# A change to a kernel

A Trainium2 kernel in Tile. Each change is traced through the code before it is run; then its result is given, and at the end why.

## The inputs

The reference program's inputs, by name, type and shape:

~~~text
L0_attn_hidden_states: float32 [8, 256, 256]
L0_attn_Wq: float32 [256, 256]
L0_attn_Wk: float32 [64, 256]
L0_attn_Wv: float32 [64, 256]
L0_attn_Wo: float32 [256, 256]
L0_ffn_gate_w: float32 [16, 256]
L0_ffn_expert_bias: float32 [16]
L0_ffn_w1: float32 [16, 256, 176]
L0_ffn_w2: float32 [16, 176, 256]
L0_ffn_w3: float32 [16, 256, 176]
L0_ffn_sw1: float32 [256, 352]
L0_ffn_sw2: float32 [352, 256]
L0_ffn_sw3: float32 [256, 352]
L0_c: float32 [8, 256]
L0_wmod: float32 [256, 1536]
~~~

## The kernel

This version passes the check below.

~~~python
import math
from contextlib import ExitStack
import concourse.bass as bass
import concourse.tile as tile
from concourse import mybir
from concourse.masks import make_identity
from concourse._compat import with_exitstack
F32 = mybir.dt.float32
AF = mybir.ActivationFunctionType
ALU = mybir.AluOpType
AX = mybir.AxisListType
PSUM = bass.MemoryType.PSUM
P = 128
B, S, HID = 8, 256, 256
NT = S // P
NK = HID // P
H, KV, D = 8, 2, 32
REP = H // KV
NH = H + 2 * KV
SW = 64
SCALAR = 256.0
QK_EPS = 1e-6
LN_EPS = 1e-5
SOFTCAP = 30.0
E, INTER, NSH = 16, 176, 2
TOPK, G, TOPK_G = 4, 4, 2
EG = E // G
NE = E + NSH
FF = NE * INTER
NFC = (FF + P - 1) // P
GRP = 4
NGRP = (NFC + GRP - 1) // GRP
@with_exitstack
def kernel_body(
    ctx: ExitStack,
    tc: tile.TileContext,
    x_in: bass.AP,
    wqkvT: bass.AP,
    woT: bass.AP,
    gate_wT: bass.AP,
    expert_bias: bass.AP,
    w1: bass.AP,
    w2: bass.AP,
    w3: bass.AP,
    sw1: bass.AP,
    sw2: bass.AP,
    sw3: bass.AP,
    c_in: bass.AP,
    wmod: bass.AP,
    rope: bass.AP,
    out: bass.AP,
):
    nc = tc.nc
    const = ctx.enter_context(tc.tile_pool(name="const", bufs=1))
    keep = ctx.enter_context(tc.tile_pool(name="keep", bufs=B))
    c_sb = const.tile([B, HID], F32)
    nc.sync.dma_start(out=c_sb, in_=c_in)
    xs = []
    for b in range(B):
        xs.append(keep.tile([P, NT, HID], F32, tag="x", name=f"x_{b}"))
    def load_x(b):
        nc.sync.dma_start(out=xs[b], in_=x_in[b].rearrange("(t p) d -> p t d", p=P))
    load_x(0)
    mctx = ctx.enter_context(ExitStack())
    mp = mctx.enter_context(tc.tile_pool(name="modw", bufs=1))
    mps = mctx.enter_context(tc.tile_pool(name="modps", bufs=2, space=PSUM))
    wmod_sb = mp.tile([P, NK, 6 * HID], F32)
    nc.sync.dma_start(out=wmod_sb, in_=wmod.rearrange("(k p) n -> p k n", p=P))
    wqkv_sb = const.tile([P, NK, NH * D], F32)
    nc.sync.dma_start(out=wqkv_sb, in_=wqkvT.rearrange("(k p) n -> p k n", p=P))
    rope_sb = const.tile([P, NT, 2, D], F32)
    nc.sync.dma_start(out=rope_sb, in_=rope.rearrange("(t p) a d -> p t a d", p=P))
    load_x(1)
    wo_sb = const.tile([P, NK, HID], F32)
    nc.sync.dma_start(out=wo_sb, in_=woT.rearrange("(k p) n -> p k n", p=P))
    gw_sb = const.tile([P, NK, E], F32)
    nc.sync.dma_start(out=gw_sb, in_=gate_wT.rearrange("(k p) n -> p k n", p=P))
    bias_sb = const.tile([P, E], F32)
    nc.sync.dma_start(
        out=bias_sb,
        in_=expert_bias.rearrange("(o e) -> o e", o=1).to_broadcast([P, E]),
    )
    for b in range(2, B):
        load_x(b)
    w13_sb = const.tile([P, NK, NE, 2 * INTER], F32)
    w2_sb = const.tile([P, NFC, HID], F32)
    for e0 in range(0, E, EG):
        for half, w in enumerate((w1, w3)):
            for k in range(NK):
                nc.sync.dma_start(
                    out=w13_sb[:, k, e0 : e0 + EG, half * INTER : (half + 1) * INTER],
                    in_=w[e0 : e0 + EG, k * P : (k + 1) * P, :].rearrange("e p h -> p e h"),
                )
    for half, w in enumerate((sw1, sw3)):
        for k in range(NK):
            nc.sync.dma_start(
                out=w13_sb[:, k, E:NE, half * INTER : (half + 1) * INTER],
                in_=w[k * P : (k + 1) * P, :].rearrange("p (s h) -> p s h", s=NSH),
            )
    n_routed = E * INTER // P
    n_shared = NSH * INTER // P
    tail = NSH * INTER - n_shared * P
    w2_rows = w2.rearrange("e h d -> (e h) d")
    for c0 in range(0, n_routed, n_routed // 2):
        c1 = c0 + n_routed // 2
        nc.sync.dma_start(
            out=w2_sb[:, c0:c1, :],
            in_=w2_rows[c0 * P : c1 * P, :].rearrange("(c p) d -> p c d", p=P),
        )
    nc.sync.dma_start(
        out=w2_sb[:, n_routed : n_routed + n_shared, :],
        in_=sw2[0 : n_shared * P, :].rearrange("(c p) d -> p c d", p=P),
    )
    nc.sync.dma_start(out=w2_sb[:tail, NFC - 1, :], in_=sw2[n_shared * P :, :])
    ident = const.tile([P, P], F32)
    make_identity(nc, ident)
    nhalf = const.tile([P, NT * NH], F32)
    nc.gpsimd.memset(nhalf, -0.5)
    cap = const.tile([P, S + P], F32)
    nc.gpsimd.memset(cap, 1.0)
    nc.gpsimd.affine_select(
        out=cap[:, 0:S], in_=cap[:, 0:S], compare_op=ALU.is_ge, fill=-1.0,
        base=0, pattern=[[1, S]], channel_multiplier=-1,
    )
    nc.gpsimd.affine_select(
        out=cap[:, 0:S], in_=cap[:, 0:S], compare_op=ALU.is_ge, fill=-1.0,
        base=SW - 1, pattern=[[-1, S]], channel_multiplier=1,
    )
    nc.gpsimd.tensor_copy(cap[:, S : S + P], cap[:, 0:P])
    pmask = const.tile([P, P], F32)
    nc.gpsimd.memset(pmask, -1.0)
    nc.scalar.activation(pmask, pmask, AF.Exp, scale=SOFTCAP)
    lowG = const.tile([P, G, G], F32)
    lowE = const.tile([P, E, E], F32)
    for low, n in ((lowG, G), (lowE, E)):
        nc.gpsimd.memset(low, 1.0)
        nc.gpsimd.affine_select(
            out=low, in_=low, compare_op=ALU.is_gt, fill=0.0,
            base=0, pattern=[[1, n], [-1, n]], channel_multiplier=0,
        )
    pick = const.tile([B, B, P], F32)
    nc.vector.tensor_copy(pick, ident[0:B, 0:B].unsqueeze(2).to_broadcast([B, B, P]))
    gates = const.tile([B, 2, HID], F32)
    modT = const.tile([P, 4, NK, B], F32)
    mod_sb = mp.tile([B, 6, HID], F32)
    sig = mp.tile([B, HID], F32)
    nc.scalar.activation(sig, c_sb, AF.Exp, scale=-1.0)
    nc.vector.tensor_scalar(sig, sig, 1.0, None, ALU.add)
    nc.vector.reciprocal(sig, sig)
    sc = mp.tile([B, HID], F32)
    nc.vector.tensor_tensor(sc, c_sb, sig, ALU.mult)
    pt = mps.tile([P, NK, B], F32, tag="pt", name="scT_ps")
    for k in range(NK):
        nc.tensor.transpose(pt[:, k, :], sc[:, k * P : (k + 1) * P], ident[:B, :B])
    scT = mp.tile([P, NK, B], F32)
    nc.vector.tensor_copy(scT, pt)
    mod_flat = mod_sb.rearrange("p a d -> p (a d)")
    for n in range(3):
        pm = mps.tile([B, 512], F32, tag="pm", name=f"mod_ps_{n}")
        for k in range(NK):
            nc.tensor.matmul(
                out=pm,
                lhsT=scT[:, k, :],
                rhs=wmod_sb[:, k, n * 512 : (n + 1) * 512],
                start=(k == 0),
                stop=(k == NK - 1),
            )
        nc.vector.tensor_copy(mod_flat[:, n * 512 : (n + 1) * 512], pm)
    for a in (1, 4):
        nc.vector.tensor_scalar(mod_sb[:, a, :], mod_sb[:, a, :], 1.0, None, ALU.add)
    pt2 = mps.tile([P, 4, NK, B], F32, tag="pt", name="modT_ps")
    for i, a in enumerate((0, 1, 3, 4)):
        for k in range(NK):
            nc.tensor.transpose(
                pt2[:, i, k, :], mod_sb[:, a, k * P : (k + 1) * P], ident[:B, :B]
            )
    nc.vector.tensor_copy(modT, pt2)
    for i, a in enumerate((2, 5)):
        g = mod_sb[:, a, :]
        sgn = mp.tile([B, HID], F32, tag="sgn", name=f"sgn_{i}")
        nc.vector.tensor_scalar(sgn, g, 0.0, 2.0, ALU.is_ge, ALU.mult)
        mag = mp.tile([B, HID], F32, tag="mag", name=f"mag_{i}")
        nc.vector.scalar_tensor_tensor(mag, g, -1.0, g, ALU.mult, ALU.max)
        nc.vector.tensor_scalar(mag, mag, 0.25, None, ALU.max)
        nc.vector.scalar_tensor_tensor(gates[:, i, :], sgn, -1.0, mag, ALU.add, ALU.mult)
    mctx.close()
    gbs, h2Ts, cws = [], [], []
    with ExitStack() as actx:
        wk = actx.enter_context(tc.tile_pool(name="wk", bufs=2))
        prob = actx.enter_context(tc.tile_pool(name="prob", bufs=3))
        ps_m = actx.enter_context(tc.tile_pool(name="ps_m", bufs=3, space=PSUM))
        ps_s = actx.enter_context(tc.tile_pool(name="ps_s", bufs=2, space=PSUM))
        ps_o = actx.enter_context(tc.tile_pool(name="ps_o", bufs=1, space=PSUM))
        def misc(name):
            return ps_m.tile([P, 512], F32, tag="mm", name=name)
        def layernorm(src, name):
            st = wk.tile([P, NT, 6], F32, tag="ln_st", name=f"st_{name}")
            mv = wk.tile([P, NT, 2], F32, tag="ln_mv", name=f"mv_{name}")
            for t in range(NT):
                nc.vector.bn_stats(st[:, t, :], src[:, t, :])
                nc.vector.bn_aggr(mv[:, t, :], st[:, t, :])
            rs = wk.tile([P, NT, 1], F32, tag="ln_rs", name=f"rs_{name}")
            nc.vector.tensor_scalar(rs, mv[:, :, 1:2], LN_EPS, None, ALU.add)
            nc.gpsimd.tensor_tensor(rs[:, :, 0], rs[:, :, 0], nhalf[:, 0:NT], ALU.pow)
            xn = wk.tile([P, NT, HID], F32, tag="xn", name=f"xn_{name}")
            for t in range(NT):
                nc.vector.tensor_scalar(
                    xn[:, t, :], src[:, t, :], mv[:, t, 0:1], rs[:, t, :],
                    ALU.subtract, ALU.mult,
                )
            return xn
        def transposed(src, name):
            pt = misc(f"pt_{name}").rearrange("p (k s) -> p k s", k=NK)
            for k in range(NK):
                for t in range(NT):
                    nc.tensor.transpose(
                        pt[:, k, t * P : (t + 1) * P], src[:, t, k * P : (k + 1) * P], ident
                    )
            return pt
        def modulate(dst, pt, i, b):
            nc.vector.tensor_scalar(
                dst[:, 0, :], pt[:, 0, :], modT[:, i + 1, 0, b : b + 1],
                modT[:, i, 0, b : b + 1], ALU.mult, ALU.add,
            )
            nc.scalar.activation(
                dst[:, 1, :], pt[:, 1, :], AF.Identity,
                bias=modT[:, i, 1, b : b + 1], scale=modT[:, i + 1, 1, b : b + 1],
            )
        st1, st2, st3 = {}, {}, {}
        def qkv_stage(b):
            xn = layernorm(xs[b], f"a{b}")
            pt = transposed(xn, f"a{b}")
            hT = wk.tile([P, NK, S], F32, tag="hT", name=f"hT_{b}")
            modulate(hT, pt, 0, b)
            raw = wk.tile([P, NT, H + KV, D], F32, tag="raw", name=f"raw_{b}")
            r = wk.tile([P, NT, NH, D], F32, tag="r", name=f"r_{b}")
            for t in range(NT):
                pq = misc(f"pq_{b}_{t}")
                for k in range(NK):
                    nc.tensor.matmul(
                        out=pq[:, 0 : NH * D],
                        lhsT=hT[:, k, t * P : (t + 1) * P],
                        rhs=wqkv_sb[:, k, :],
                        start=(k == 0),
                        stop=(k == NK - 1),
                    )
                pqh = pq[:, 0 : NH * D].rearrange("p (h d) -> p h d", d=D)
                nc.scalar.copy(raw[:, t], pqh[:, 0 : H + KV, :])
                nc.scalar.copy(r[:, t, H + KV : NH, :], pqh[:, H + KV : NH, :])
            rot = wk.tile([P, NT, H + KV, D], F32, tag="scr", name=f"rot_{b}")
            hd = D // 2
            for t in range(NT):
                shape = [P, H + KV, D]
                nc.gpsimd.tensor_tensor(
                    r[:, t, 0 : H + KV, :], raw[:, t],
                    rope_sb[:, t, 0, :].unsqueeze(1).to_broadcast(shape), ALU.mult,
                )
            for lo, hi in ((0, hd), (hd, 0)):
                nc.vector.tensor_tensor(
                    rot[:, :, :, lo : lo + hd], raw[:, :, :, hi : hi + hd],
                    rope_sb[:, :, 1, lo : lo + hd].unsqueeze(2)
                    .to_broadcast([P, NT, H + KV, hd]),
                    ALU.mult,
                )
            nc.vector.tensor_tensor(
                r[:, :, 0 : H + KV, :], r[:, :, 0 : H + KV, :], rot, ALU.add
            )
            rf = r.rearrange("p t h d -> p (t h) d")
            n = NT * NH
            mean = wk.tile([P, n], F32, tag="mean", name=f"mean_{b}")
            nc.vector.tensor_reduce(mean, rf, AX.X, ALU.add)
            nc.vector.tensor_scalar(mean, mean, 1.0 / D, None, ALU.mult)
            nc.vector.tensor_tensor(
                rf, rf, mean.unsqueeze(2).to_broadcast([P, n, D]), ALU.subtract
            )
            sq = wk.tile([P, n, D], F32, tag="scr", name=f"sq_{b}")
            nc.scalar.activation(sq, rf, AF.Square)
            rstd = wk.tile([P, NT, NH], F32, tag="rstd", name=f"rstd_{b}")
            rstdf = rstd.rearrange("p t h -> p (t h)")
            nc.vector.tensor_reduce(rstdf, sq, AX.X, ALU.add)
            nc.vector.tensor_scalar(rstdf, rstdf, 1.0 / D, QK_EPS, ALU.mult, ALU.add)
            nc.gpsimd.tensor_tensor(rstdf, rstdf, nhalf, ALU.pow)
            qn = wk.tile([P, NT, H, D], F32, tag="qn", name=f"qn_{b}")
            nc.vector.tensor_tensor(
                qn, r[:, :, 0:H, :],
                rstd[:, :, 0:H].unsqueeze(3).to_broadcast([P, NT, H, D]), ALU.mult,
            )
            kn = wk.tile([P, NT, KV, REP, D], F32, tag="kn", name=f"kn_{b}")
            for t in range(NT):
                shape = [P, KV, REP, D]
                nc.gpsimd.tensor_tensor(
                    kn[:, t],
                    r[:, t, H : H + KV, :].unsqueeze(2).to_broadcast(shape),
                    rstd[:, t, H : H + KV].unsqueeze(2).unsqueeze(3).to_broadcast(shape),
                    ALU.mult,
                )
            va = wk.tile([P, NT, KV, D + 1], F32, tag="va", name=f"va_{b}", bufs=3)
            nc.gpsimd.memset(va[:, :, :, D : D + 1], 1.0)
            nc.vector.tensor_tensor(
                va[:, :, :, 0:D], r[:, :, H + KV : NH, :],
                rstd[:, :, H + KV : NH].unsqueeze(3).to_broadcast([P, NT, KV, D]), ALU.mult,
            )
            st1[b] = (qn, kn, va)
        def qk_transpose_stage(b):
            qn, kn, va = st1.pop(b)
            qT = wk.tile([P, NK, S], F32, tag="qT", name=f"qT_{b}")
            kT = wk.tile([P, KV, S], F32, tag="kT", name=f"kT_{b}")
            pt = transposed(qn.rearrange("p t h d -> p t (h d)"), f"q{b}")
            nc.scalar.copy(qT, pt)
            pt = transposed(kn.rearrange("p t g r d -> p t (g r d)"), f"k{b}")
            nc.vector.tensor_copy(kT, pt)
            st2[b] = (qT, kT, va)
        def attention_stage(b):
            qT, kT, va = st2.pop(b)
            at = wk.tile([P, NT, H, D], F32, tag="at", name=f"at_{b}")
            scale = SCALAR / math.sqrt(D) / SOFTCAP
            probs, outs = {}, {}
            def scores(pr):
                c = 2 * pr // REP
                ps = ps_s.tile([P, 2, 512], F32, tag="sc", name=f"sc_{b}_{pr}")
                for j in range(2):
                    r0 = ((2 * pr + j) % REP) * D
                    rows = slice(r0, r0 + D)
                    nc.tensor.matmul(
                        out=ps[:, j, 0:S], lhsT=kT[rows, c, 0:P], rhs=qT[rows, c, :],
                        start=True, stop=True,
                    )
                    nc.tensor.matmul(
                        out=ps[:, j, S : S + P], lhsT=kT[rows, c, P:S], rhs=qT[rows, c, P:S],
                        start=True, stop=True,
                    )
                th = prob.tile([P, 2, S + P], F32, tag="th", name=f"th_{b}_{pr}")
                nc.scalar.activation(th, ps[:, :, 0 : S + P], AF.Tanh, scale=scale)
                nc.vector.tensor_tensor(
                    th, th, cap.unsqueeze(1).to_broadcast([P, 2, S + P]), ALU.min
                )
                nc.scalar.activation(th, th, AF.Exp, scale=SOFTCAP)
                probs[pr] = th
            def values(pr):
                pe = probs.pop(pr)
                c = 2 * pr // REP
                if c not in outs:
                    outs[c] = ps_o.tile([P, NT, REP, 64], F32, tag="o", name=f"o_{b}_{c}")
                po = outs[c]
                for j in range(2):
                    i = (2 * pr + j) % REP
                    for t, blocks in enumerate(
                        (
                            (pe[:, j, 0:P], pmask),
                            (pe[:, j, P:S], pe[:, j, S : S + P]),
                        )
                    ):
                        for kb, lhsT in enumerate(blocks):
                            nc.tensor.matmul(
                                out=po[:, t, i, 0 : D + 1], lhsT=lhsT, rhs=va[:, kb, c, :],
                                start=(kb == 0), stop=(kb == NT - 1),
                            )
                if (2 * pr + 2) % REP == 0:
                    rec = wk.tile([P, NT, REP], F32, tag="rec", name=f"rec_{b}_{c}")
                    nc.vector.reciprocal(rec, po[:, :, :, D])
                    nc.vector.tensor_tensor(
                        at[:, :, c * REP : (c + 1) * REP, :], po[:, :, :, 0:D],
                        rec.unsqueeze(3).to_broadcast([P, NT, REP, D]), ALU.mult,
                    )
            npr = H // 2
            for pr in range(npr + 1):
                if pr < npr:
                    scores(pr)
                if pr >= 1:
                    values(pr - 1)
            st3[b] = at
        def project_stage(b):
            at = st3.pop(b)
            pg = misc(f"pg_{b}")
            nc.tensor.matmul(
                out=pg, lhsT=pick[:, b, :], rhs=gates.rearrange("p a d -> p (a d)"),
                start=True, stop=True,
            )
            ga = wk.tile([P, HID], F32, tag="ga", name=f"ga_{b}")
            gb = keep.tile([P, HID], F32, tag="gb", name=f"gb_{b}")
            nc.scalar.copy(ga, pg[:, 0:HID])
            nc.scalar.copy(gb, pg[:, HID : 2 * HID])
            pt = transposed(at.rearrange("p t h d -> p t (h d)"), f"o{b}")
            aT = wk.tile([P, NK, S], F32, tag="aT", name=f"aT_{b}")
            nc.scalar.copy(aT, pt)
            pw = misc(f"pw_{b}").rearrange("p (t d) -> p t d", t=NT)
            for t in range(NT):
                for k in range(NK):
                    nc.tensor.matmul(
                        out=pw[:, t, :], lhsT=aT[:, k, t * P : (t + 1) * P], rhs=wo_sb[:, k, :],
                        start=(k == 0), stop=(k == NK - 1),
                    )
            ao = wk.tile([P, NT, HID], F32, tag="ao", name=f"ao_{b}")
            nc.vector.tensor_tensor(
                ao, pw, ga.unsqueeze(1).to_broadcast([P, NT, HID]), ALU.mult
            )
            nc.gpsimd.tensor_tensor(xs[b], xs[b], ao, ALU.add)
            gbs.append(gb)
            st3[b] = layernorm(xs[b], f"f{b}")
        def route_stage(b):
            pt = transposed(st3.pop(b), f"f{b}")
            h2T = keep.tile([P, NK, S], F32, tag="h2T", name=f"h2T_{b}")
            modulate(h2T, pt, 2, b)
            h2Ts.append(h2T)
            pr = misc(f"pr_{b}")[:, 0 : NT * E].rearrange("p (t e) -> p t e", t=NT)
            for t in range(NT):
                for k in range(NK):
                    nc.tensor.matmul(
                        out=pr[:, t, :], lhsT=h2T[:, k, t * P : (t + 1) * P], rhs=gw_sb[:, k, :],
                        start=(k == 0), stop=(k == NK - 1),
                    )
            def small(shape, tag, bufs=2):
                return wk.tile(shape, F32, tag=tag, name=f"{tag}_{b}", bufs=bufs)
            sg = small([P, NT, E], "sg")
            nc.scalar.activation(sg, pr, AF.Exp, scale=-1.0)
            nc.vector.tensor_scalar(sg, sg, 1.0, None, ALU.add)
            nc.vector.reciprocal(sg, sg)
            sb = small([P, NT, E], "sb")
            nc.vector.tensor_tensor(
                sb, sg, bias_sb.unsqueeze(1).to_broadcast([P, NT, E]), ALU.add
            )
            gs = small([P, NT, G], "gs")
            nc.vector.tensor_reduce(
                gs, sb.rearrange("p t (g e) -> p t g e", g=G), AX.X, ALU.max
            )
            def beaten(v, n, low, tag):
                shape = [P, NT, n, n]
                mine = v.unsqueeze(3).to_broadcast(shape)
                other = v.unsqueeze(2).to_broadcast(shape)
                gt = small(shape, f"gt{tag}", 1)
                nc.vector.tensor_tensor(gt, other, mine, ALU.is_gt)
                eq = small(shape, f"eq{tag}", 1)
                nc.vector.tensor_tensor(eq, other, mine, ALU.is_equal)
                for t in range(NT):
                    nc.gpsimd.tensor_tensor(eq[:, t], eq[:, t], low, ALU.mult)
                nc.vector.tensor_tensor(gt, gt, eq, ALU.add)
                return gt
            gtg = beaten(gs, G, lowG, "g")
            rg = small([P, NT, G], "rg")
            nc.vector.tensor_reduce(rg, gtg, AX.X, ALU.add)
            gm = small([P, NT, G, EG], "gm")
            nc.vector.tensor_scalar(
                gm, rg.unsqueeze(3).to_broadcast([P, NT, G, EG]), float(TOPK_G), None, ALU.is_lt
            )
            gmf = gm.rearrange("p t g e -> p t (g e)")
            gte = beaten(sb, E, lowE, "e")
            nc.vector.tensor_tensor(
                gte, gte, gmf.unsqueeze(2).to_broadcast([P, NT, E, E]), ALU.mult
            )
            re = small([P, NT, E], "re")
            nc.vector.tensor_reduce(re, gte, AX.X, ALU.add)
            nc.vector.scalar_tensor_tensor(re, re, float(TOPK), gmf, ALU.is_lt, ALU.mult)
            nc.vector.tensor_tensor(re, re, sg, ALU.mult)
            ws = small([P, NT], "ws")
            nc.vector.tensor_reduce(ws, re, AX.X, ALU.add)
            nc.vector.reciprocal(ws, ws)
            cw = keep.tile([P, NT, NE], F32, tag="cw", name=f"cw_{b}")
            nc.gpsimd.memset(cw[:, :, E:NE], 1.0)
            nc.vector.tensor_tensor(
                cw[:, :, 0:E], re, ws.unsqueeze(2).to_broadcast([P, NT, E]), ALU.mult
            )
            cws.append(cw)
        for s in range(B + 2):
            if 0 <= s - 1 < B:
                qk_transpose_stage(s - 1)
            if s < B:
                qkv_stage(s)
            if 0 <= s - 2 < B:
                project_stage(s - 2)
            if 0 <= s - 1 < B:
                attention_stage(s - 1)
            if 0 <= s - 2 < B:
                route_stage(s - 2)
    hp = ctx.enter_context(tc.tile_pool(name="hp", bufs=2))
    sp = ctx.enter_context(tc.tile_pool(name="sp", bufs=3))
    ps_u = ctx.enter_context(tc.tile_pool(name="ps_u", bufs=3, space=PSUM))
    ps_t = ctx.enter_context(tc.tile_pool(name="ps_t", bufs=2, space=PSUM))
    ps_y = ctx.enter_context(tc.tile_pool(name="ps_y", bufs=2, space=PSUM))
    hs, hTs, ys = {}, {}, {}
    def up(u, e):
        b, t = divmod(u, NT)
        if e == 0:
            hs[u] = hp.tile([P, FF], F32, tag="h", name=f"h_{u}")
        pu = ps_u.tile([P, 512], F32, tag="u", name=f"u_{u}_{e}")
        for k in range(NK):
            nc.tensor.matmul(
                out=pu[:, 0 : 2 * INTER],
                lhsT=h2Ts[b][:, k, t * P : (t + 1) * P],
                rhs=w13_sb[:, k, e, :],
                start=(k == 0), stop=(k == NK - 1),
            )
        si = sp.tile([P, INTER], F32, tag="si", name=f"si_{u}_{e}")
        nc.scalar.activation(si, pu[:, 0:INTER], AF.Silu)
        nc.vector.scalar_tensor_tensor(
            hs[u][:, e * INTER : (e + 1) * INTER], si, cws[b][:, t, e : e + 1],
            pu[:, INTER : 2 * INTER], ALU.mult, ALU.mult,
        )
    def chunks(g):
        return [(i, c, min(P, FF - c * P)) for i, c in enumerate(range(g * GRP, min(NFC, (g + 1) * GRP)))]
    def turn(u, g):
        pt = ps_t.tile([P, GRP, P], F32, tag="t", name=f"t_{u}_{g}")
        hT = sp.tile([P, GRP, P], F32, tag="ht", name=f"ht_{u}_{g}")
        for i, c, n in chunks(g):
            nc.tensor.transpose(pt[:n, i, :], hs[u][:, c * P : c * P + n], ident)
        last = chunks(g)
        n = last[0][2]
        dst, src = hT[:n, 0 : len(last), :], pt[:n, 0 : len(last), :]
        if g % 2 == 0:
            nc.vector.tensor_copy(dst, src)
        else:
            nc.scalar.copy(dst, src)
        hTs[u, g] = hT
    def down(u, g):
        b, t = divmod(u, NT)
        if g == 0:
            ys[u] = ps_y.tile([P, 512], F32, tag="y", name=f"y_{u}")
        y = ys[u]
        hT = hTs.pop((u, g))
        for i, c, n in chunks(g):
            nc.tensor.matmul(
                out=y[:, 0:HID], lhsT=hT[:n, i, :], rhs=w2_sb[:n, c, :],
                start=(c == 0), stop=(c == NFC - 1),
            )
        if g == NGRP - 1:
            o = sp.tile([P, HID], F32, tag="o", name=f"out_{u}")
            nc.vector.tensor_tensor(o, y[:, 0:HID], gbs[b], ALU.mult)
            nc.gpsimd.tensor_tensor(o, o, xs[b][:, t, :], ALU.add)
            nc.sync.dma_start(out=out[b, t * P : (t + 1) * P, :], in_=o)
    todo = {}
    nu = B * NT
    for u in range(nu):
        for g in range(NGRP):
            done = u * NE + (min(FF, (g + 1) * GRP * P) - 1) // INTER
            todo.setdefault(done + 2, []).append((turn, u, g))
            todo.setdefault(done + 3, []).append((down, u, g))
    for i in range(nu * NE + 4):
        if i < nu * NE:
            up(*divmod(i, NE))
        for f, u, g in todo.pop(i, ()):
            f(u, g)
    assert not todo
def _rope_tables(np):
    inv = np.float32(1.0) / np.power(
        np.float32(1000000.0), np.arange(0, D, 2, dtype=np.float32) / np.float32(D)
    ).astype(np.float32)
    freqs = np.arange(S, dtype=np.float32)[:, None] * inv[None, :]
    cos, sin = np.cos(freqs), np.sin(freqs)
    return np.stack(
        [np.concatenate([cos, cos], -1), np.concatenate([-sin, sin], -1)], axis=1
    ).astype(np.float32)
def kernel(**inputs):
    import numpy as _np
    import concourse.bacc as _bacc
    import concourse.tile as _tile
    from concourse import mybir as _mybir
    from concourse.bass_utils import run_bass_kernel_spmd as _run
    a = {k: _np.asarray(v) for k, v in inputs.items()}
    feeds = [
        ("x", a["L0_attn_hidden_states"]),
        (
            "wqkvT",
            _np.concatenate([a["L0_attn_Wq"], a["L0_attn_Wk"], a["L0_attn_Wv"]], axis=0).T,
        ),
        ("woT", a["L0_attn_Wo"].T),
        ("gate_wT", a["L0_ffn_gate_w"].T),
        ("expert_bias", a["L0_ffn_expert_bias"]),
        ("w1", a["L0_ffn_w1"]),
        ("w2", a["L0_ffn_w2"]),
        ("w3", a["L0_ffn_w3"]),
        ("sw1", a["L0_ffn_sw1"]),
        ("sw2", a["L0_ffn_sw2"]),
        ("sw3", a["L0_ffn_sw3"]),
        ("c", a["L0_c"]),
        ("wmod", a["L0_wmod"]),
        ("rope", _rope_tables(_np)),
    ]
    nc = _bacc.Bacc("TRN2", target_bir_lowering=False, num_devices=1)
    arrays, args = {}, []
    for name, v in feeds:
        v = _np.ascontiguousarray(v)
        arrays[f"in_{name}_dram"] = v
        args.append(
            nc.dram_tensor(
                f"in_{name}_dram", v.shape, _mybir.dt.from_np(v.dtype), kind="ExternalInput"
            ).ap()
        )
    args.append(nc.dram_tensor("out_0_dram", (B, S, HID), F32, kind="ExternalOutput").ap())
    with _tile.TileContext(nc) as tc:
        kernel_body(tc, *args)
    r = _run(nc, [arrays], core_ids=[0])
    return r.results[0]["out_0_dram"]
~~~

## The check

Each version is built for the chip and then run in the instruction-level simulator with its race detector on. The run must end, and the outputs must be finite and agree with the reference within bounds. A version can fail by a data race, a semaphore race, a deadlock, NaN or inf, wrong values, a read of memory that it has not written, or a refusal by the build. The simulator fills memory that was never written with NaN and refuses most reads of bytes that still belong to an earlier tile. Tile gives a tile its slot at its first write; tiles of one tag take their slots in the order in which the code first writes them, while other ready work may be reordered; a deadlock over slots is found when the kernel is built.

## Change 1, to the kernel above

~~~diff
--- before.py
+++ after.py
@@ -188,8 +188,8 @@
     with ExitStack() as actx:
         wk = actx.enter_context(tc.tile_pool(name="wk", bufs=2))
         prob = actx.enter_context(tc.tile_pool(name="prob", bufs=3))
-        ps_m = actx.enter_context(tc.tile_pool(name="ps_m", bufs=3, space=PSUM))
-        ps_s = actx.enter_context(tc.tile_pool(name="ps_s", bufs=2, space=PSUM))
+        ps_m = actx.enter_context(tc.tile_pool(name="ps_m", bufs=4, space=PSUM))
+        ps_s = actx.enter_context(tc.tile_pool(name="ps_s", bufs=1, space=PSUM))
         ps_o = actx.enter_context(tc.tile_pool(name="ps_o", bufs=1, space=PSUM))
         def misc(name):
             return ps_m.tile([P, 512], F32, tag="mm", name=name)
@@ -314,7 +314,7 @@
             qT, kT, va = st2.pop(b)
             at = wk.tile([P, NT, H, D], F32, tag="at", name=f"at_{b}")
             scale = SCALAR / math.sqrt(D) / SOFTCAP
-            probs, outs = {}, {}
+            probs, sums = {}, {}
             def scores(pr):
                 c = 2 * pr // REP
                 ps = ps_s.tile([P, 2, 512], F32, tag="sc", name=f"sc_{b}_{pr}")
@@ -339,35 +339,45 @@
             def values(pr):
                 pe = probs.pop(pr)
                 c = 2 * pr // REP
-                if c not in outs:
-                    outs[c] = ps_o.tile([P, NT, REP, 64], F32, tag="o", name=f"o_{b}_{c}")
-                po = outs[c]
-                for j in range(2):
-                    i = (2 * pr + j) % REP
-                    for t, blocks in enumerate(
-                        (
-                            (pe[:, j, 0:P], pmask),
-                            (pe[:, j, P:S], pe[:, j, S : S + P]),
+                pv = ps_o.tile([D + 1, 2, S], F32, tag="pv", name=f"pv_{b}_{pr}")
+                nc.tensor.matmul(
+                    out=pv, lhsT=va[:, 0, c, :], rhs=pe[:, :, 0:S], start=True, stop=False
+                )
+                nc.tensor.matmul(
+                    out=pv[:, :, P:S], lhsT=va[:, 1, c, :], rhs=pe[:, :, S : S + P],
+                    start=False, stop=False,
+                )
+                nc.tensor.matmul(
+                    out=pv[:, :, 0:P], lhsT=va[:, 1, c, :],
+                    rhs=pmask.unsqueeze(1).to_broadcast([P, 2, P]),
+                    start=False, stop=True,
+                )
+                vs = prob.tile([D + 1, 2, S], F32, tag="vs", name=f"vs_{b}_{pr}", bufs=2)
+                nc.scalar.copy(vs, pv)
+                sums[pr] = vs
+            def normalise(pr):
+                vs = sums.pop(pr)
+                po = ps_o.tile([P, NT, 2, 64], F32, tag="po", name=f"po_{b}_{pr}")
+                for t in range(NT):
+                    for j in range(2):
+                        nc.tensor.transpose(
+                            po[:, t, j, 0 : D + 1], vs[:, j, t * P : (t + 1) * P],
+                            ident[: D + 1, : D + 1],
                         )
-                    ):
-                        for kb, lhsT in enumerate(blocks):
-                            nc.tensor.matmul(
-                                out=po[:, t, i, 0 : D + 1], lhsT=lhsT, rhs=va[:, kb, c, :],
-                                start=(kb == 0), stop=(kb == NT - 1),
-                            )
-                if (2 * pr + 2) % REP == 0:
-                    rec = wk.tile([P, NT, REP], F32, tag="rec", name=f"rec_{b}_{c}")
-                    nc.vector.reciprocal(rec, po[:, :, :, D])
-                    nc.vector.tensor_tensor(
-                        at[:, :, c * REP : (c + 1) * REP, :], po[:, :, :, 0:D],
-                        rec.unsqueeze(3).to_broadcast([P, NT, REP, D]), ALU.mult,
-                    )
+                rec = wk.tile([P, NT, 2], F32, tag="rec", name=f"rec_{b}_{pr}")
+                nc.vector.reciprocal(rec, po[:, :, :, D])
+                nc.vector.tensor_tensor(
+                    at[:, :, 2 * pr : 2 * pr + 2, :], po[:, :, :, 0:D],
+                    rec.unsqueeze(3).to_broadcast([P, NT, 2, D]), ALU.mult,
+                )
             npr = H // 2
-            for pr in range(npr + 1):
+            for pr in range(npr + 2):
                 if pr < npr:
                     scores(pr)
-                if pr >= 1:
+                if 0 <= pr - 1 < npr:
                     values(pr - 1)
+                if pr >= 2:
+                    normalise(pr - 2)
             st3[b] = at
         def project_stage(b):
             at = st3.pop(b)
@@ -390,7 +400,7 @@
                         out=pw[:, t, :], lhsT=aT[:, k, t * P : (t + 1) * P], rhs=wo_sb[:, k, :],
                         start=(k == 0), stop=(k == NK - 1),
                     )
-            ao = wk.tile([P, NT, HID], F32, tag="ao", name=f"ao_{b}")
+            ao = wk.tile([P, NT, HID], F32, tag="ao", name=f"ao_{b}", bufs=1)
             nc.vector.tensor_tensor(
                 ao, pw, ga.unsqueeze(1).to_broadcast([P, NT, HID]), ALU.mult
             )
~~~

### Trace

1. The hunks in the diff's order.
   - Pools: `ps_m` goes from `bufs=3` to 4 and `ps_s` from 2 to 1; tag "sc" is `[P, 2, 512]` F32, two banks per slot.
   - `outs` becomes `sums`.
   - `values(pr)`: a tile "pv" `[D + 1, 2, S]` = [33, 2, 256] in `ps_o`, three matmuls with `va` stationary, and an ACT copy into `vs` (pool `prob`, `bufs=2`).
   - `normalise(pr)`: a tile "po" `[P, 2, 2, 64]` in `ps_o`, four transposes, `rec` `[P, 2, 2]`, one multiply into `at`.
   - The loop runs `npr + 2` = 6 trips.
   - `ao` goes from two slots to one.

2. PSUM banks. `ps_m` takes 4 × 1. `ps_s` takes 1 × 2. `ps_o` now has two tags with one slot each: "pv" is 2 × 256 × 4 = 2048 bytes, exactly one bank, and "po" is 2 × 2 × 64 × 4 = 1024 bytes, padded to one. The total is 4 + 2 + 2 = 8 of 8. The `mps` pool was closed by `mctx.close()` before, and the `ps_u` family opens after the `with` block ends. It fits.

3. SBUF, in bytes per partition, since `vs` adds 2 × 2048.
   - const: 1024 + 3072 + 512 + 2048 + 128 + 64 + 50688 + 25600 + 512 + 96 + 1536 + 512 + 64 + 1024 + 4096 + 2048 + 256 = 93280.
   - keep: 8 × (2048 + 1024 + 2048 + 144) = 42112.
   - wk with two slots: 48 + 16 + 8 + 2048 (xn) + 2048 (hT) + 2560 (raw) + 3072 (r) + 3072 (scr) + 96 + 96 + 2048 (qn) + 2048 (kn) + 2048 (qT) + 2048 (kT) + 2048 (at) + 16 (rec) + 1024 (ga) + 2048 (aT) + 128 + 128 + 32 + 32 + 128 + 128 + 8 = 26976, doubled 53952.
   - wk others: va 3 × 528 = 1584; ao 2048; gtg and eqg 256; gte and eqe 4096. The wk sum is 61936.
   - prob: th 3 × 3072 = 9216, vs 4096, so 13312.
   
   The total is 210640. Rounding each tile to 32 bytes adds 192 (ln_st, ln_mv, ln_rs, rec, ws), 48 (va) and 128 (cw), giving 211008. The usable size that the Trainium skill's SBUF page gives, 224 − 16 = 208 KiB, is 212992. About 1984 bytes remain. A second `ao` slot would have reached 213056, so `bufs=1` is what makes it fit. The later phase drops wk and prob and needs 25344 for `h` plus a small `sp`, so it is lower.

4. Are the first matmul's operands legal and its sums right? `lhsT=va[:, 0, c, :]` is [128, 33], and `rhs=pe[:, :, 0:S]` is [128, 2, 256] with a row step of 384, so N = 512. The output is 33 partitions × 512 fp32 in one bank, within the one-bank limit. Both operands start at partition 0. In `scores`, columns 0:S of `th` hold keys 0..127 against all 256 queries, and S:S+P hold keys 128..255 against queries 128..255. So matmul 1 gives key block 0 for all queries. Matmul 2 adds `va[:, 1, c, :]` with `pe[:, :, S : S + P]` into `pv[:, :, P:S]`, queries 128..255. Matmul 3 adds key block 1 weighted by `pmask` into queries 0..127. The removed code paired `(pe[:, j, 0:P], pmask)` for t = 0 and `(pe[:, j, P:S], pe[:, j, S : S + P])` for t = 1: the same sums, transposed. `pmask` is constant exp(-30) in every element, so exchanging its axes changes nothing. Broadcasting it with a zero step on a moving read repeats a source only, and its shape [128, 2, 128] matches the output slice.

5. Written-bits. Matmul 1 has `start=True` over all 512 columns, so it clears the bank's bits in the two quadrants that 33 partitions touch and sets every column. Matmuls 2 and 3 have `start=False` and find set bits, so each adds. No other group opens in this bank, as "pv" owns it whole. Does the missing stop on columns P:S matter? Matmul 2 carries `stop=False`, and only matmul 3, over 0:P, carries `stop=True`. The PSUM page of the Trainium skill says `last_mm` acts as no flag and that a synchronised read of a partial sum is allowed. The read comes after all three in data dependency, so the values are complete. A stricter check of the simulator on this flag is not shown.

6. Evacuation. `nc.scalar.copy(vs, pv)` reads 33 partitions × 512 and fills all of `vs`, including row 32, the sum row from the column of ones in `va`. Partitions 33..63 of the bank are never read. ACT may read PSUM, and fp32 goes into SBUF.

7. Transposes. `vs[:, j, t * P : (t + 1) * P]` is [33, 128]; the output `po[:, t, j, 0 : D + 1]` is [128, 33]; the identity slice is [33, 33]. The shapes agree. The four outputs sit at element offsets 0, 64, 128 and 192. Does one transpose's flag spoil another's data? Clearing touches bits, not data, and nothing accumulates here, so no. Columns 33..63 of each block stay unwritten; are they read? The reads are `po[:, :, :, D]` (column 32) and `po[:, :, :, 0:D]`, both inside 0..32. Closed.

8. Head order. Head 2·pr + j is written to `at[:, :, 2 * pr : 2 * pr + 2, :]`. For pr = 3, c = 6 // 4 = 1 and the heads are 6 and 7; for pr = 1, c = 0 and the heads are 2 and 3. The removed code used `c * REP + i` with i = (2·pr + j) % 4, the same index. `rec` [P, 2, 2] matches `po[:, :, :, D]`, and the multiply has one PSUM input, with `rec` in SBUF. All eight heads get written over pr = 0..3.

9. Loop by hand.
   - Trip 0: scores(0).
   - Trip 1: scores(1), values(0).
   - Trip 2: scores(2), values(1), normalise(0).
   - Trip 4: values(3), normalise(2).
   - Trip 5: the guard `pr - 1 < npr` is 4 < 4, false, so only normalise(3).
   
   Every `probs` and `sums` key is popped after it is set.

10. Slots and cycles. vs(1) is written while vs(0) waits: two slots. vs(2) in trip 3 reuses vs(0), which normalise(0) read in trip 2. th needs at most two of three. "pv" of pair k waits for the ACT copy of pair k−1, whose inputs are earlier matmuls. "po" waits for the DVE multiply of the previous pair. With one "sc" slot, scores(pr+1) waits for Tanh(pr), which depends on scores(pr). Per trip the code order is PE: S(pr), V(pr−1), T(pr−2); ACT: tanh(pr), exp(pr), copy(pr−1); DVE: min(pr), rec, mul(pr−2). Each wait points back in code order, so no cycle forms.

11. Does one "sc" slot let two row tiles write one bank at once? j = 0 and j = 1 use row groups r0 = 0/32 or 64/96, in separate banks. The next pair's writes reach the same banks only after Tanh has read the whole slot, so the earlier matmuls are complete. "pv" and "po" lie in banks of their own.

12. `ao` with one slot: the only reader is `nc.gpsimd.tensor_tensor(xs[b], xs[b], ao, ALU.add)`, written right after. The next write of `ao` is one stage later and waits for that read. No cycle arises, as the add needs only `xs[b]` and `ao`.

13. Weighing. Banks are exactly eight, SBUF fits with about 2 KB, the sums and indices agree, and no slot cycle shows. The riskiest access is the ACT read of `pv` after a group closed only over `pv[:, :, 0:P]`. The group opens on `out=pv, lhsT=va[:, 0, c, :], rhs=pe[:, :, 0:S], start=True`, which sets every column before the two additions. The forecast is a pass; the remaining doubt is the tight SBUF total and the partial stop.

Verdict before the run: it passes the check (chance of passing: 84 in 100).

### Result

The version passed the check.

## Why change 1 passed

A near version was refused by the build:

~~~text
ValueError: Not enough space for pool "prob" with 13 kb per partition, max_allocated=0 in MemoryType.SB. There was 12.78125 kb per partition left
  Pool allocated at kernel.py:190
  line 599, in kernel: kernel_body(tc, *args)
~~~

From that version to this one:

~~~diff
--- before.py
+++ after.py
@@ -401,5 +401,5 @@
                         start=(k == 0), stop=(k == NK - 1),
                     )
-            ao = wk.tile([P, NT, HID], F32, tag="ao", name=f"ao_{b}")
+            ao = wk.tile([P, NT, HID], F32, tag="ao", name=f"ao_{b}", bufs=1)
             nc.vector.tensor_tensor(
                 ao, pw, ga.unsqueeze(1).to_broadcast([P, NT, HID]), ALU.mult
~~~

The deciding place is SBUF. The change adds `vs` with `bufs=2` to pool `prob`: [33, 2, 256] F32 is 2048 bytes per partition, 4096 for two slots. With 3 × 3072 for `th`, that makes 13312 bytes, the message's 13 kb. The near version differs only in leaving `ao` at the pool's two slots. Its message leaves 12.78125 kb, or 13088 bytes, so `prob` was 224 bytes short. `bufs=1` on `ao` returns one slot of [P, NT, HID], 2048 bytes, so 1824 should remain. The deciding rule, from the message, is that a pool is refused when its per-partition size exceeds what is left.

One slot is enough for `ao`: its only reader, `nc.gpsimd.tensor_tensor(xs[b], xs[b], ao, ALU.add)`, follows its write, and the next write comes a stage later.

The rewritten sum also holds. `out=pv, lhsT=va[:, 0, c, :], rhs=pe[:, :, 0:S], start=True` covers all 512 columns of the bank on its 33 partitions, and the two later matmuls add with `start=False` into queries 128..255 and 0..127. By the Trainium skill's PSUM page, a matmul without `first_mm` adds where the bit is set. `pmask` is constant, so its changed orientation alters nothing.

The trace in hindsight. The forecast was right. Step 3 decided it, finding that `bufs=1` "is what makes it fit", which the near version's refusal confirms. Its listed tile sizes recount to 210640, and 211008 with rounding, but its margin is false: "About 1984 bytes remain". The message gives 224 bytes short with the second slot, so 2048 − 224 = 1824 remain. The sum to 213056, only 64 over 212992, thus misses 160 bytes; where they go is not printed. Steps 4, 5 and 8 close the new sums, written bits and head order, and step 12 closes the single `ao` slot. The pass settles, for the simulator, the doubt about `stop=True` covering only `pv[:, :, 0:P]`; the chip was not run.

To carry over. When a change adds a double-buffered SBUF tile to a nearly full kernel, add up every pool in bytes, and for a tag cut to one slot check that its last reader comes before the next write without needing that write.
